# A change to a kernel

A Trainium2 kernel in raw Bass. Each change is traced through the code before it is run; then its result is given, and at the end why.

## The inputs

From the reference program:

~~~python
kernel_name = 'mk_decoder_postln_d1_seqx_r8_c02a98'
~~~

The reference program's inputs, by name, type and shape:

~~~text
x: float32 [16, 128, 256]
ctx_2048: float32 [16, 128, 256]
mask_SxS2_bc0: bool [128, 128]
mask_BxS2_bk0: bool [16, 128]
L0_attn_wq_a: float32 [256, 192]
L0_attn_q_a_ln_w: float32 [192]
L0_attn_wq_b: float32 [192, 3072]
L0_attn_wkv_a: float32 [256, 128]
L0_attn_kv_a_ln_w: float32 [64]
L0_attn_wkv_b: float32 [64, 4096]
L0_attn_wo: float32 [2048, 256]
L0_xattn_Wq: float32 [256, 256]
L0_xattn_bq: float32 [256]
L0_xattn_Wk: float32 [64, 256]
L0_xattn_bk: float32 [64]
L0_xattn_Wv: float32 [64, 256]
L0_xattn_bv: float32 [64]
L0_xattn_Wo: float32 [256, 256]
L0_xattn_bo: float32 [256]
L0_ffn_w_router: float32 [256, 8]
L0_ffn_w_fc: float32 [8, 256, 256]
L0_ffn_w_proj: float32 [8, 256, 256]
~~~

## The kernel

This version passes the check below. Parts that the changes do not touch are left out, as marked.

~~~python
from contextlib import ExitStack
import numpy as np
import concourse.bass as bass
from concourse import mybir
F32 = mybir.dt.float32
F32R = mybir.dt.float32r
BF16 = mybir.dt.bfloat16
U8 = mybir.dt.uint8
U32 = mybir.dt.uint32
ALU = mybir.AluOpType
ACT = mybir.ActivationFunctionType
AX = mybir.AxisListType
B, S, D = 16, 128, 256
KT_D = D // 128
H, QL, KL, DR, DN, DV = 16, 192, 64, 64, 128, 128
QB = QL - 128
HC = 4
NCA = H // HC
XH, G, HD = 32, 8, 8
NCX = XH // HC
HALF = G // 2
SLOT = HALF * HD
E, TOPK = 8, 2
TC = 4
NCH = B // TC
# ... lines 26 to 29 left out
def decoder_layer(nc, io):
    with ExitStack() as ctx:
# ... lines 32 to 35 left out
        def sem(name):
            return ctx.enter_context(nc.semaphore(name))
# ... lines 38 to 52 left out
        carry = sb("carry", [128, 1])
# ... lines 54 to 57 left out
        wfcl = sb("wfcl", [128, KT_D, E, D], F32R)
# ... lines 59 to 72 left out
        wr = sb("wr", [128, KT_D, E])
        wfch = sb("wfch", [128, KT_D, E, D], F32R)
        wfc = stage1[:].rearrange("p (k e d) -> p k e d", k=KT_D, e=E)
        wpj = stage2[:].rearrange("p (e k c) -> p e k c", e=E, k=KT_D)
# ... lines 77 to 99 left out
        Pa = sb("Pa", [128, 2, 512])
# ... lines 101 to 144 left out
        wa = loaded("wa", [128, KT_D, 320])
        xw = loaded("xw", [128, KT_D, 640])
        setup_only.close()
        x2c = sb("x2c", [128, TC, D])
        x2T = sb("x2T", [128, KT_D, TC * 128])
        x2Th = sb("x2Th", [128, KT_D, TC * 128], F32R)
        x2Tl = sb("x2Tl", [128, KT_D, TC * 128], F32R)
        lg = sb("lg", [128, TC, E])
        top = sb("top", [128, TC, E])
        topi = sb("topi", [128, TC, E], U32)
        topf = sb("topf", [128, TC, 2])
        dd = sb("dd", [128, TC])
        p2e = sb("p2e", [128, TC])
        p2d = sb("p2d", [128, TC])
        pr = sb("pr", [128, TC, 2])
        oh1 = sb("oh1", [128, TC, E])
        oh2 = sb("oh2", [128, TC, E])
        wt = sb("wt", [128, TC, E])
# ... lines 163 to 168 stand in the diff
        rs3 = sb("rs3", [128, TC])
        qb, ob = ps("qb"), ps("ob")
        sa = [ps("sa0"), ps("sa1")]
        mb, xo = ps("mb"), ps("xo")
        sx = [ps("sx0"), ps("sx1")]
# ... lines 174 to 180 left out
        wf_ok = sem("wf_ok")
# ... lines 182 to 185 left out
        d_x2 = sem("d_x2")
# ... lines 187 to 201 left out
        v_qT = sem("v_qT")
# ... lines 203 to 207 left out
        a_pT = sem("a_pT")
# ... lines 209 to 214 left out
        v_l1 = sem("v_l1")
# ... lines 216 to 237 left out
        b_pT = sem("b_pT")
# ... lines 239 to 243 left out
        q_y = sem("q_y")
        w_l2 = sem("w_l2")
        g_l2 = sem("g_l2")
# ... lines 247 to 252 stand in the diff
        f_v = sem("f_v")
        f_p2 = sem("f_p2")
        f_h = sem("f_h")
        f_r = sem("f_r")
        f_sq = sem("f_sq")
        f_y = sem("f_y")
        f_ac = sem("f_ac")
        f_ln = sem("f_ln")
        f_gl = sem("f_gl")
        f_st = sem("f_st")
        def there(i):
            return not isinstance(i, int) or 0 <= i < B
        def have(eng, s, i, per, k):
            if there(i):
                eng.wait_ge(s, i * per + k)
        def freed(eng, s, i, per, k):
            have(eng, s, i - 1, per, k)
        def mla_chunk(j, c):
            return j + c // NCA, c % NCA
        def xat_chunk(x, c):
            return x + c // NCX, c % NCX
        def pipeline(eng, step):
            for j in range(-1, LOOP_FROM):
                step(j)
            with eng.Fori(LOOP_FROM, B - 2) as j:
# ... lines 278 to 289 stand in the diff
        @block.sync
        def _(sp):
            def bc(ap, n):
                return ap.partition_broadcast(128)
            loads = [
                (ident[:], io["c_ident"]), (causal[:], io["c_causal"]), (cosine[:], io["c_cos"]),
                (wa[:], io["wa"].rearrange("(k p) n -> p k n", p=128)),
                (qln[:], io["qln"]), (kvln[:], bc(io["kvln"], KL)),
                (sine[:], io["c_sin"]), (groupsel[:], io["c_groupsel"]), (eidx[:], io["c_eidx"]),
                (wqnT, io["wqnT"]), (stage3[:, 0:2048].rearrange("p (k h c) -> p k h c", k=2, h=H), io["wkvT"]),
                (wpe, io["wpe"]), (wo_s, io["wo"].rearrange("(h p) c -> p h c", p=128)),
                (xw[:], io["xw"].rearrange("(k p) n -> p k n", p=128)),
                (bqkv[:], bc(io["bqkv"], 384)), (bo[:], bc(io["bo"], D)),
                (ssmask8[:], io["ssmask"]), (wr[:], io["wr"].rearrange("(k p) n -> p k n", p=128)),
            ]
            assert len(loads) == n_setup
            for dst, src in loads:
                sp.dma_start(dst, src).then_inc(d_ld, 16)
            def load_xT(i):
                freed(sp, a_xs, i, 2, 2)
                sp.dma_start(xT[:], io["xT"][:, :, bass.ds(i * S, S)]).then_inc(d_x, 16)
            def load_x_res(i):
                freed(sp, v_l1, i, 3, 1)
                sp.dma_start(x_res[:], io["x"][i]).then_inc(d_xr, 16)
            def load_ctx(i):
                freed(sp, b_xs, i, 2, 1)
                freed(sp, w_xs, i, 2, 1)
                sp.dma_start(ctxT[:], io["ctxT"][:, :, bass.ds(i * S, S)]).then_inc(d_c, 16)
            def load_pad(i):
                freed(sp, w_cm, i, 1, 1)
                sp.dma_start(pad8[:], io["padmask"][i].partition_broadcast(128)).then_inc(d_p, 16)
            def store_x2(i):
# ... lines 322 to 327 stand in the diff
                if there(j): load_ctx(j)
                if there(j): load_pad(j)
                if isinstance(j, int) and j == -1:
# ... lines 331 to 349 stand in the diff
        def _(pe):
            pe.wait_ge(c_ok, N_CONST)
            for n in range(NCA):
                if n >= 2:
                    pe.wait_ge(s_lo, 2 * (n - 2) + 2)
                bank = sa[n % 2]
                for j in range(HC):
                    h = HC * n + j
                    pe.matmul(bank[:, j * KL:(j + 1) * KL], wqnT[:, h, 0:128], wkT[:, h, :], start=True, stop=True)
                    last = pe.matmul(bank[:, 256 + j * KL:256 + (j + 1) * KL], wqnT[:, h, 128:256], wkT[:, h, :],
                                     start=True, stop=True)
                last.then_inc(s_p, 1)
                if n >= 2:
                    pe.wait_ge(s_hi, 3 * (n - 2) + 3)
                bank = sx[n % 2]
                for j in range(HC):
                    h = HC * n + j
                    last = pe.matmul(bank[64 * (j % 2):64 * (j % 2) + 64, (j // 2) * D:(j // 2 + 1) * D],
                                     wvT[:, h, :], wo_s[:, h, :], start=True, stop=True)
                last.then_inc(s_p, 1)
# ... lines 370 to 372 left out
            def split_matmul(out, terms):
                for k, (w, m) in enumerate(terms):
                    last = pe.matmul(out, w, m, start=(k == 0), stop=(k == len(terms) - 1))
                return last
            def mla_latents(i):
                have(pe, a_xs, i, 2, 2)
                freed(pe, a_oT, i, NCA, 1)
                terms = []
                for k in range(KT_D):
                    terms += [(xTh[:, k, :], wah[:, k, :]), (xTh[:, k, :], wal[:, k, :]), (xTl[:, k, :], wah[:, k, :])]
                split_matmul(ob[:, 0:320], terms).then_inc(p_a, 1)
            def mla_latents_T(i):
# ... lines 385 to 389 left out
                pe.transpose(qb[:, 256:384], kvn[:], ident[:]).then_inc(p_aT, 1)
# ... lines 391 to 399 left out
            def mla_query_T(i, n):
                have(pe, g_rp, i, 2 * NCA, 2 * n + 2)
                for j in range(HC):
                    last = pe.transpose(qb[:, j * 128:(j + 1) * 128], Qs[:, j, :], ident[:])
                last.then_inc(p_qT, 1)
            def mla_scores(i, n):
# ... lines 406 to 410 left out
                bank = sa[n % 2]
# ... lines 412 to 416 left out
            def mla_probs_T(i, n):
                have(pe, a_ex, i, NCA, n + 1)
                for j in range(HC):
                    last = pe.transpose(sa[n % 2][:, j * 128:(j + 1) * 128], Pa[:, n % 2, j * 128:(j + 1) * 128], ident[:])
                last.then_inc(p_pT, 1)
            def mla_values(i, n):
# ... lines 423 to 431 left out
                for j in range(HC):
                    last = pe.matmul(ob[:, j * 65:(j + 1) * 65], PTa[:, n % 2, j * 128:(j + 1) * 128], kv[:],
                                     start=True, stop=True)
                last.then_inc(p_pv, 1)
            def mla_out_T(i, n):
                have(pe, v_o, i, NCA, n + 1)
                for k in range(2):
                    last = pe.transpose(ob[:, k * 128:(k + 1) * 128],
# ... lines 440 to 444 left out
            def xat_x_T(i):
                have(pe, v_x1, i, 1, 1)
                have(pe, w_l2, i - 2, 3, 1)
                for k in range(KT_D):
                    last = pe.transpose(mb[:, k * 128:(k + 1) * 128], x1[:, k * 128:(k + 1) * 128], ident[:])
                last.then_inc(q_xT, 1)
            def xat_qkv(i):
                have(pe, b_xs, i, 2, 2)
                have(pe, w_xs, i, 2, 2)
                for lo, hi, t0 in ((0, 256, 0), (256, 384, 2)):
                    terms = []
# ... lines 456 to 458 left out
                    last = split_matmul(mb[:, lo:hi], terms)
                last.then_inc(q_qkv, 1)
            def xat_keys_T(i):
                have(pe, b_ar, i, 2, 2)
                have(pe, g_ar, i, 2, 1)
                for k in range(2):
                    last = pe.transpose(mb[:, k * 128:(k + 1) * 128],
                                        karr[:, k].rearrange("p a b c -> p (a b c)"), ident[:])
                last.then_inc(q_kT, 1)
            def xat_queries_T(i, half):
# ... lines 469 to 473 left out
                for r in range(HC):
                    last = pe.transpose(mb[:, r * 128:(r + 1) * 128],
                                        qarr[:, half * HC + r].rearrange("p a b -> p (a b)"), ident[:])
                last.then_inc(q_qx, 1)
            def xat_scores(i, n):
# ... lines 479 to 487 left out
                bank = sx[n % 2]
# ... lines 489 to 491 left out
            def xat_probs_T(i, n):
                have(pe, b_ex, i, NCX, n + 1)
                for j in range(HC):
                    last = pe.transpose(sx[n % 2][:, j * 128:(j + 1) * 128], Px[:, n % 2, j * 128:(j + 1) * 128], ident[:])
                last.then_inc(q_pT, 1)
            def xat_values(i, n):
# ... lines 498 to 501 left out
                for j in range(HC):
                    c = (n * HC + j) * (HD + 1)
                    last = pe.matmul(xo[:, c:c + HD + 1], PTx[:, n % 2, j * 128:(j + 1) * 128],
                                     vx[:, (n // HC) * HALF + j, :], start=True, stop=True)
                last.then_inc(q_pv, 1)
            def xat_out_T(i):
                have(pe, w_o, i, 3, 3)
                have(pe, b_qx, i + 1, 2, 2)
                for k in range(KT_D):
                    last = pe.transpose(mb[:, k * 128:(k + 1) * 128],
                                        Ox[:, k * 16:(k + 1) * 16, :].rearrange("p h c -> p (h c)"), ident[:])
                last.then_inc(q_oT, 1)
            def xat_project(i):
                have(pe, b_oT, i, 1, 1)
                have(pe, w_oT, i, 1, 1)
                terms = []
                for k in range(KT_D):
                    terms += [(OTxh[:, k, :], xwh[:, k, 384:640]), (OTxh[:, k, :], xwl[:, k, 384:640]),
                              (OTxl[:, k, :], xwh[:, k, 384:640])]
                split_matmul(mb[:, 0:D], terms).then_inc(q_y, 1)
            def piece(x, c):
                if there(xat_chunk(x, c + 2)[0]): xat_scores(*xat_chunk(x, c + 2))
                if there(xat_chunk(x, c + 1)[0]): xat_probs_T(*xat_chunk(x, c + 1))
# ... lines 525 to 530 stand in the diff
                    piece(j - 2, 2 * n)
                    if n == 0 and there(j - 3): xat_out_T(j - 3)
                    if n == 1 and there(j - 1): xat_x_T(j - 1)
                    if n == 3 and there(j - 1): xat_queries_T(j - 1, 1)
# ... lines 535 to 538 left out
                    if n == 0 and there(j - 3): xat_project(j - 3)
                    if n == 1 and there(j - 1): xat_qkv(j - 1)
                    if there(j): mla_out_T(j, n)
                    if there(mla_chunk(j, n + 2)[0]): mla_query_T(*mla_chunk(j, n + 2))
# ... lines 543 to 589 stand in the diff
            act.activation(identb[:], ident[:], ACT.Copy).then_inc(c_ok, 1)
            act.activation(causalb[:], causal[:], ACT.Copy).then_inc(c_ok, 1)
            act.activation(wah[:], wa[:], ACT.Copy).then_inc(c_ok, 1)
            act.activation(xwh[:], xw[:], ACT.Copy).then_inc(c_ok, 1)
            act.activation(ssmask[:], ssmask8[:], ACT.Copy, scale=-BIG).then_inc(c_ok, 1)
            for k in range(2):
                act.activation(WQh[:, k, :, 0:DR], wpe[:, k], ACT.Copy, scale=qln[:, k:k + 1]).then_inc(c_ok, 1)
            for n in range(NCA):
                hs = slice(HC * n, HC * n + HC)
                act.wait_ge(s_p, 2 * n + 1)
                for k in range(2):
                    act.activation(WQh[:, k, hs, DR:128],
                                   sa[n % 2][:, k * 256:(k + 1) * 256].rearrange("p (h c) -> p h c", h=HC),
                                   ACT.Copy, scale=qln[:, k:k + 1]).then_inc(s_hi, 1)
                act.wait_ge(s_p, 2 * n + 2)
                act.activation(VO[:, 2 * n:2 * n + 2, :], sx[n % 2][:].rearrange("p (k c) -> p k c", k=2), ACT.Copy)\
                   .then_inc(s_hi, 1)
            def mla_split(i):
                have(act, d_x, i, 16, 16)
                freed(act, p_a, i, 1, 1)
                act.activation(xTh[:], xT[:], ACT.Copy).then_inc(a_xs, 1)
            def mla_squares(i):
                have(act, p_a, i, 1, 1)
                freed(act, g_rs, i, 2, 2)
                act.activation(sqj[:], ob[:, 0:QL], ACT.Square, scale=float(QL ** -0.5), accum_out=ms[:, 0:1]).then_inc(a_sq, 1)
# ... lines 615 to 617 left out
            def mla_latents_take(i):
                have(act, p_aT, i, 1, 1)
                act.activation(qAh[:], qb[:, 0:128], ACT.Copy).then_inc(a_aT, 1)
                act.activation(qBs[:], qb[:, 128:256], ACT.Copy).then_inc(a_aT, 1)
                act.activation(KT[:], qb[:, 256:384], ACT.Copy).then_inc(a_aT, 1)
            def mla_query_take(i, n):
                have(act, p_q, i, NCA, n + 1)
                act.activation(Qs[:].rearrange("p h c -> p (h c)"), qb[:], ACT.Copy).then_inc(a_q, 1)
            def mla_exp(i, n):
                have(act, v_sub, i, NCA, n + 1)
                act.activation(Pa[:, n % 2, :], Pa[:, n % 2, :], ACT.Exp, scale=MLA_SCALE).then_inc(a_ex, 1)
            def mla_probs_take(i, n):
# ... lines 630 to 634 left out
                act.activation(PTa[:, n % 2, :], sa[n % 2][:], ACT.Copy).then_inc(a_pT, 1)
# ... lines 636 to 639 left out
            def xat_split_ctx(i):
                have(act, d_c, i, 16, 16)
                freed(act, q_qkv, i, 1, 1)
                act.activation(xch[:, 2:4, :], ctxT[:], ACT.Copy).then_inc(b_xs, 1)
            def xat_split_x(i):
                have(act, q_xT, i, 1, 1)
                act.activation(xch[:, 0:2, :].rearrange("p k t -> p (k t)"), mb[:, 0:256], ACT.Copy).then_inc(b_xs, 1)
            def xat_arrange_hi(i):
                have(act, w_qkv, i, 1, 1)
                freed(act, q_qx, i, 2, 2)
                act.activation(qarr[:, :, 0:2, :].bitcast(F32R),
                               qkv[:, 0:256].rearrange("p (n c) -> p n c", n=NCX).unsqueeze(2).to_broadcast([128, NCX, 2, SLOT]),
                               ACT.Copy).then_inc(b_ar, 1)
                act.activation(karr[:, :, :, 0, :].bitcast(F32R),
                               qkv[:, 256:320].rearrange("p (n c) -> p n c", n=2).unsqueeze(2).to_broadcast([128, 2, 2, SLOT]),
                               ACT.Copy).then_inc(b_ar, 1)
            def xat_queries_take(i, half):
                have(act, q_qx, i, 2, half + 1)
                freed(act, q_s, i, NCX, (half + 1) * HC)
                act.activation(QX[:, half * HC:(half + 1) * HC, :].rearrange("p n t -> p (n t)"), mb[:], ACT.Copy)\
                   .then_inc(b_qx, 1)
            def xat_exp(i, n):
                have(act, w_sub, i, NCX, n + 1)
                act.activation(Px[:, n % 2, :], Px[:, n % 2, :], ACT.Exp, scale=XAT_SCALE).then_inc(b_ex, 1)
            def xat_probs_take(i, n):
                have(act, q_pT, i, NCX, n + 1)
                if n >= 2:
                    have(act, q_pv, i, NCX, n - 1)
                else:
                    freed(act, q_pv, i, NCX, n + NCX - 1)
                act.activation(PTx[:, n % 2, :], sx[n % 2][:], ACT.Copy).then_inc(b_pT, 1)
            def xat_out_take(i):
                have(act, q_oT, i, 1, 1)
# ... lines 673 to 678 stand in the diff
                    if there(xat_chunk(j - 2, 2 * n + 2)[0]): xat_exp(*xat_chunk(j - 2, 2 * n + 2))
                    if n == 0 and there(j - 3): xat_out_take(j - 3)
                    if n == 1 and there(j - 1): xat_split_x(j - 1)
# ... lines 682 to 686 left out
                    if n == 0 and there(j + 1): mla_squares(j + 1)
                    if n == 1 and there(j - 1): xat_arrange_hi(j - 1)
                    if n == 2 and there(j - 1): xat_queries_take(j - 1, 0)
# ... lines 690 to 712 stand in the diff
            dve.memset(zero[:], 0.0).then_inc(c_ok, 1)
            dve.memset(rms_eps[:], RMS_EPS).then_inc(c_ok, 1)
            dve.memset(ln_eps[:], LN_EPS).then_inc(c_ok, 1)
# ... lines 716 to 718 left out
            dve.tensor_tensor(stage3[:, 0:2048].rearrange("p (h c) -> p h c", c=KL),
                              stage3[:, 0:2048].rearrange("p (h c) -> p h c", c=KL),
                              kvln[:].unsqueeze(1).to_broadcast([128, 2 * H, KL]), ALU.mult).then_inc(c_ok, 1)
# ... lines 722 to 724 left out
            for k in range(2):
                dve.scalar_tensor_tensor(WQl[:, k, :, 0:DR], wpe[:, k], qln[:, k:k + 1], f32(WQh[:, k, :, 0:DR]),
                                         ALU.mult, ALU.subtract).then_inc(c_lo, 1)
            for n in range(NCA):
                hs = slice(HC * n, HC * n + HC)
# ... lines 730 to 735 left out
            def mla_split(i):
                have(dve, a_xs, i, 2, 1)
                dve.tensor_tensor(xTl[:], xT[:], f32(xTh[:]), ALU.subtract).then_inc(a_xs, 1)
            def mla_normalise(i):
# ... lines 740 to 743 left out
                dve.tensor_scalar(qraw[:], ob[:, 128:QL], rstd[:, 0:1], None, ALU.mult).then_inc(v_qk, 1)
                dve.tensor_tensor(kc[:], ob[:, 256:320], cosine[:], ALU.mult).then_inc(v_qk, 1)
                dve.tensor_tensor(ks[:].rearrange("p (a c) -> p a c", a=2),
                                  ob[:, 256:320].rearrange("p (a c) -> p a c", a=2)[:, ::-1, :],
                                  sine[:].rearrange("p (a c) -> p a c", a=2), ALU.mult).then_inc(v_qk, 1)
                dve.tensor_scalar(qn[:, 0:128], ob[:, 0:128], rstd[:, 0:1], None, ALU.mult).then_inc(v_qk, 1)
                dve.tensor_scalar(kvn[:, 64:128], ob[:, QL:QL + KL], rstd[:, 1:2], None, ALU.mult).then_inc(v_qk, 1)
            def mla_latents_lo(i):
                have(dve, a_aT, i, 3, 3)
                dve.tensor_tensor(qAl[:], qb[:, 0:128], f32(qAh[:]), ALU.subtract).then_inc(v_aT, 1)
            def mla_rotate_sine(i, n):
# ... lines 755 to 759 left out
                dve.tensor_tensor(rsin[:].rearrange("p h (a c) -> p h a c", a=2),
                                  Qs[:, :, 0:DR].rearrange("p h (a c) -> p h a c", a=2)[:, :, ::-1, :],
                                  sine[:].rearrange("p (a c) -> p a c", a=2).unsqueeze(1).to_broadcast([128, HC, 2, DR // 2]),
                                  ALU.mult).then_inc(v_rp, 1)
            def mla_query_T_take(i, n):
# ... lines 765 to 769 left out
                dve.tensor_copy(QT[:], qb[:]).then_inc(v_qT, 1)
            def mla_max(i, n):
# ... lines 772 to 776 left out
                bank = sa[n % 2][:].rearrange("p (h s) -> p h s", h=HC)
                dve.tensor_reduce(mxa[:], bank, AX.X, ALU.max).then_inc(v_mx, 1)
# ... lines 779 to 821 left out
            def xat_mask(i):
                have(dve, d_p, i, 16, 16)
                freed(dve, q_s, i, NCX, NCX)
                dve.scalar_tensor_tensor(comb[:], pad8[:], -BIG, ssmask[:], ALU.mult, ALU.add).then_inc(w_cm, 1)
            def xat_keys(i, half):
                have(dve, q_kT, i, 1, 1)
                freed(dve, q_s, i, NCX, (half + 1) * HC)
                dve.tensor_tensor(KX[:, half], mb[:, half * 128:(half + 1) * 128].unsqueeze(1).to_broadcast([128, HALF, 128]),
                                  groupsel[:].unsqueeze(2).to_broadcast([128, HALF, 128]), ALU.mult).then_inc(w_kx, 1)
            def xat_max(i, n):
# ... lines 832 to 834 left out
                bank = sx[n % 2][:].rearrange("p (h s) -> p h s", h=HC)
                dve.tensor_reduce(mxx[:, n, :], bank, AX.X, ALU.max).then_inc(w_mx, 1)
# ... lines 837 to 839 left out
            def xat_out_norm(i):
                have(dve, q_pv, i, NCX, NCX)
                o = xo[:, 0:XH * (HD + 1)].rearrange("p (h c) -> p h c", h=XH)
                dve.scalar_tensor_tensor(den[:].unsqueeze(2), mxx[:, NCX - 1, 0:1].unsqueeze(1).to_broadcast([128, XH, 1]), -BIG / 2,
                                         o[:, :, HD:HD + 1], ALU.is_gt, ALU.mult).then_inc(w_o, 1)
# ... lines 845 to 854 left out
            def xat_norm_stats(i):
# ... lines 856 to 858 left out
                dve.tensor_tensor(r2[:], x1b[:], mb[:, 0:D], ALU.add).then_inc(w_l2, 1)
                have(dve, w_l2, i, 3, 1)
                dve.bn_stats(st2[:], r2[:]).then_inc(w_l2, 1)
# ... lines 862 to 864 left out
                dve.bn_aggr(mv2[:], st2[:]).then_inc(w_l2, 1)
            def xat_norm(i):
                have(dve, g_l2, i, 2, 2)
                freed(dve, d_x2, i, 16, 16)
                dve.tensor_scalar(x2[:], r2[:], mv2[:, 0:1], rs2[:], ALU.subtract, ALU.mult).then_inc(w_x2, 1)
            def step(j):
                for n in range(NCA):
# ... lines 872 to 887 left out
                        xat_keys(j - 1, 1)
                        xat_mask(j - 1)
                    if n == 3 and there(j - 2): xat_out_norm(j - 2)
# ... lines 891 to 944 stand in the diff
                dve.wait_ge(f_ln, c * F_LN + TC)
# ... lines 946 to 958 stand in the diff
            def power(dst, var, tmp, eps, s, i, per=2):
                gp.tensor_tensor(tmp, var, eps.to_broadcast(list(tmp.shape)), ALU.add).then_inc(s, 1)
                gp.wait_ge(s, i * per + 1)
# ... lines 962 to 966 left out
            def mla_rest(i):
                have(gp, v_qk, i, 5, 3)
                freed(gp, p_aT, i, 1, 1)
                gp.tensor_tensor(kvn[:, 0:64], kc[:], ks[:], ALU.add).then_inc(g_qk, 1)
# ... lines 971 to 973 left out
            def mla_keep_values(i):
                have(gp, v_qk, i, 5, 5)
                freed(gp, p_pv, i, NCA, NCA)
                gp.tensor_tensor(kv[:, 0:KL], kvn[:, 64:128], zero[:].to_broadcast([128, KL]), ALU.add).then_inc(g_kv, 1)
            def mla_rotate(i, n):
# ... lines 979 to 983 left out
                gp.tensor_tensor(Qs[:, :, 0:DR], rcos[:], rsin[:], ALU.add).then_inc(g_rp, 1)
# ... lines 985 to 988 left out
            def xat_keep(i):
                have(gp, v_x1, i, 1, 1)
                freed(gp, g_xb, i, 1, 1)
                gp.tensor_tensor(x1k[:], x1[:], zero[:].to_broadcast([128, D]), ALU.add).then_inc(g_x1, 1)
            def xat_keep_biased(i):
                have(gp, g_x1, i, 1, 1)
                freed(gp, w_l2, i, 3, 1)
                gp.tensor_tensor(x1b[:], x1k[:], bo[:], ALU.add).then_inc(g_xb, 1)
            def xat_arrange_lo(i):
# ... lines 998 to 1001 left out
                gp.tensor_tensor(qarr[:, :, 2:4, :],
                                 qkv[:, 0:256].rearrange("p (n c) -> p n c", n=NCX).unsqueeze(2).to_broadcast([128, NCX, 2, SLOT]),
                                 qarr[:, :, 0:2, :], ALU.subtract).then_inc(g_ar, 1)
            def xat_keep_values(i):
                have(gp, w_qkv, i, 1, 1)
                freed(gp, q_pv, i, NCX, NCX)
                gp.tensor_tensor(vx[:, :, 0:HD], qkv[:, 320:384].rearrange("p (g d) -> p g d", g=G),
                                 zero[:].unsqueeze(2).to_broadcast([128, G, HD]), ALU.add).then_inc(g_vx, 1)
            def xat_norm(i):
                have(gp, w_l2, i, 3, 3)
                freed(gp, w_x2, i, 1, 1)
                power(rs2[:], mv2[:, 1:2], ve2[:], ln_eps[:], g_l2, i)
            def step(j):
                for n in range(NCA):
# ... lines 1016 to 1019 left out
                    if n == 2 and there(j - 1): xat_arrange_lo(j - 1)
                    if there(mla_chunk(j, n + 2)[0]): mla_rotate(*mla_chunk(j, n + 2))
                    if n == 0 and there(j - 3): xat_norm(j - 3)
# ... lines 1023 to 1045 stand in the diff
    a = {k: np.asarray(v) for k, v in inputs.items()}
    x, ctx = a["x"], a["ctx_2048"]
    wq_b = a["L0_attn_wq_b"].reshape(QL, H, DN + DR)
    wkv_b = a["L0_attn_wkv_b"].reshape(KL, H, DN + DV)
    rest = slice(128, QL)
# ... lines 1051 to 1057 left out
    def tokens_last(v):
        return v.reshape(B * S, KT_D, 128).transpose(2, 1, 0)
# ... lines 1060 to 1088 left out
    io = {k: nc.dram_tensor(f"in_{k}", v.shape, mybir.dt.from_np(v.dtype), kind="ExternalInput").ap()
          for k, v in arrays.items()}
    io["out"] = nc.dram_tensor("out_x", (B, S, D), F32, kind="ExternalOutput").ap()
# ... lines 1092 to 1094 left out
~~~

## The check

Each version is built for the chip and then run in the instruction-level simulator with its race detector on. The run must end, and the outputs must be finite and agree with the reference within bounds. A version can fail by a data race, a semaphore race, a deadlock, NaN or inf, wrong values, a read of memory that it has not written, or a refusal by the build. The simulator fills memory that was never written with NaN and refuses most reads of bytes that still belong to an earlier tile. The race detector takes semaphore waits and drains, with what follows from them, as order. Queue order serves between TensorE's matmuls and transposes, except in the row-tile case below; on another engine it does not order a compute instruction's write after an earlier compute instruction's read, whatever the distance. It also counts as data races, when nothing orders them, two engines on one PSUM bank and 32-partition quadrant, reads included; two matmuls from different row tiles of one tiling mode into one bank and quadrant; and two Pool instructions in which different Q7 cores both read or both write the same 16 partitions, the cores being counted from each operand's start partition. A wait on an engine's compute instruction covers its earlier compute instructions. Most reads of SBUF or PSUM bytes last written under another tensor's name are refused, padding included.

## Change 1, to the kernel above

~~~diff
--- before.py
+++ after.py
@@ -163,6 +163,7 @@
         hr = sb("hr", [128, 2, 512])
         h2 = sb("h2", [128, 2, KT_D, 512])
         acc = sb("acc", [128, TC, D])
+        y3 = Pa[:].rearrange("p a (t d) -> p (a t) d", d=D)
         st3 = sb("st3", [128, TC, 6])
         mv3 = sb("mv3", [128, TC, 2])
         ve3 = sb("ve3", [128, TC])
@@ -247,6 +248,7 @@
         w_x2 = sem("w_x2")
         f_ld = sem("f_ld")
         f_T = sem("f_T")
+        f_ev = sem("f_ev")
         f_hi = sem("f_hi")
         f_lo = sem("f_lo")
         f_lg = sem("f_lg")
@@ -278,12 +280,31 @@
                 step(j)
             for j in range(B - 2, B + 3):
                 step(j)
+        def phase_b_begins(j, n):
+            return isinstance(j, int) and (j, n) == (B, 0)
+        def early_expert(j, n):
+            e = (j - B) * NCA + n - 1 if isinstance(j, int) else -1
+            return [e] if 0 <= e < E else []
+        def first(c):
+            return isinstance(c, int) and c == 0
+        def final(c):
+            return isinstance(c, int) and c == NCH - 1
+        def prepare_at(c):
+            return E - 1 if first(c) else E - 3
+        def route_at(c):
+            return E - 1 if first(c) else E - 2
+        def chunks(eng, expert):
+            with eng.Fori(1, NCH - 1) as c:
+                for e in range(E):
+                    expert(c, e)
+            for e in range(E):
+                expert(NCH - 1, e)
         def earlier(eng, s, c, per, k):
             if not isinstance(c, int) or (c == 0 and k > 0):
                 eng.wait_ge(s, c * per + k)
         LOOP_FROM = 4
         N_CONST, N_LO = 14, 4
-        F_V, F_LN, F_AC = 13, 3 * TC, 1 + TC * E
+        F_V, F_LN, F_AC = 13, 3 * TC, TC * E
         n_setup = 18
         SETUP = 16 * n_setup
         block = ctx.enter_context(nc.Block())
@@ -322,6 +343,8 @@
                 have(sp, w_x2, i, 1, 1)
                 sp.dma_start(x2_hbm[i], x2[:]).then_inc(d_x2, 16)
             def step(j):
+                if phase_b_begins(j, 0): load_chunk(0)
+                if isinstance(j, int) and j == B + 1: load_chunk(1)
                 if there(j + 2): load_xT(j + 2)
                 if there(j): load_x_res(j)
                 if there(j - 3): store_x2(j - 3)
@@ -331,19 +354,20 @@
                     sp.wait_ge(s_p, 2 * NCA)
                     sp.dma_start(wfc, io["wfc"]).then_inc(wf_ld, 16)
                     sp.dma_start(wpj, io["wpj"]).then_inc(wf_ld, 16)
-            load_xT(0)
-            pipeline(sp, step)
-            sp.wait_ge(d_x2, 16 * B)
             def load_chunk(c):
+                if not first(c):
+                    sp.wait_ge(f_ac, c * F_AC + (TC - F_AC))
+                sp.wait_ge(d_x2, 16 * min(B, TC * (c + 1)) if isinstance(c, int) else 16 * B)
                 sp.dma_start(x2c[:], x2_hbm[bass.ds(c * TC, TC)].rearrange("t p d -> p t d")).then_inc(f_ld, 16)
             def store_chunk(c):
                 sp.wait_ge(f_ln, c * F_LN + F_LN)
-                sp.dma_start(io["out"][bass.ds(c * TC, TC)].rearrange("t p d -> p t d"), acc[:]).then_inc(f_st, 16)
-            load_chunk(0)
-            with sp.Fori(1, NCH) as c:
-                sp.wait_ge(f_ac, c * F_AC + (1 - F_AC))
-                load_chunk(c)
-                store_chunk(c - 1)
+                sp.dma_start(io["out"][bass.ds(c * TC, TC)].rearrange("t p d -> p t d"), y3[:]).then_inc(f_st, 16)
+            load_xT(0)
+            pipeline(sp, step)
+            store_chunk(0)
+            with sp.Fori(1, NCH - 1) as c:
+                load_chunk(c + 1)
+                store_chunk(c)
             store_chunk(NCH - 1)
             sp.wait_ge(f_st, 16 * NCH)
         @block.tensor
@@ -525,6 +549,7 @@
                 if there(x): xat_values(x, c)
             def step(j):
                 for n in range(NCA):
+                    if phase_b_begins(j, n): prepare_T(0)
                     if n == 0 and there(j - 1): mla_project(j - 1)
                     if there(mla_chunk(j, n + 1)[0]): mla_scores(*mla_chunk(j, n + 1))
                     if n == 2 and there(j + 1): mla_latents_T(j + 1)
@@ -543,47 +568,66 @@
                     if n == 0 and there(j + 1): mla_latents(j + 1)
                     if n == 2 and there(j - 1): xat_queries_T(j - 1, 0)
                     if there(mla_chunk(j, n + 1)[0]): mla_probs_T(*mla_chunk(j, n + 1))
-            pipeline(pe, step)
-            pe.wait_ge(wf_ok, 2)
-            hb, yb = [sa[0], sa[1]], [sx[0], sx[1]]
-            def chunk(c):
+                    if phase_b_begins(j, n): route(0)
+                    for e in early_expert(j, n): expert(0, e)
+            def prepare_T(c):
                 pe.wait_ge(f_ld, c * 16 + 16)
+                if isinstance(c, int) and c == 0:
+                    pe.wait_ge(a_pT, B * NCA)
+                    pe.wait_ge(wf_ok, 2)
+                elif isinstance(c, int) and c == 1:
+                    pe.wait_ge(b_pT, B * NCX)
                 for k in range(KT_D):
-                    bank = (qb, mb)[k]
+                    bank = (sa if isinstance(c, int) and c == 0 else sx)[k]
                     for t in range(TC):
                         last = pe.transpose(bank[:, t * 128:(t + 1) * 128], x2c[:, t, k * 128:(k + 1) * 128], ident[:])
                     last.then_inc(f_T, 1)
-                pe.wait_ge(f_lo, c * KT_D + KT_D)
+            def route(c):
+                pe.wait_ge(f_ev, c * KT_D + KT_D)
+                if isinstance(c, int) and c == 0:
+                    pe.wait_ge(v_qT, B * NCA)
+                elif isinstance(c, int) and c == 1:
+                    pe.wait_ge(w_l2, B * 3)
+                bank = qb if isinstance(c, int) and c == 0 else mb
                 for t in range(TC):
-                    split_matmul(ob[:, t * E:(t + 1) * E],
-                                 [(x2T[:, k, t * 128:(t + 1) * 128], wr[:, k, :]) for k in range(KT_D)])\
-                        .then_inc(f_lg, 1)
-                def hidden(e):
-                    for m in range(2):
-                        earlier(pe, f_r, c, 2 * E, 2 * (e - 1) + m + 1)
-                        terms = []
-                        for k in range(KT_D):
-                            w = slice(m * 128, (m + 1) * 128)
-                            terms += [(wfch[:, k, e, w], x2Th[:, k, :]), (wfcl[:, k, e, w], x2Th[:, k, :]),
-                                      (wfch[:, k, e, w], x2Tl[:, k, :])]
-                        split_matmul(hb[m][:], terms).then_inc(f_h, 1)
-                def project(e):
-                    pe.wait_ge(f_sq, c * (2 * E) + (2 * e + 2))
-                    for q in range(2):
-                        earlier(pe, f_ac, c, F_AC, (e - 1) * TC + 2 * q + 3 - (e == 0))
-                        for u in range(2):
-                            t = 2 * q + u
-                            last = split_matmul(yb[q][:, u * D:(u + 1) * D],
-                                                [(h2[:, e % 2, k, t * 128:(t + 1) * 128], wpj[:, e, k, :]) for k in range(KT_D)])
-                        last.then_inc(f_y, 1)
-                hidden(0)
-                for e in range(E):
-                    if e + 1 < E:
-                        hidden(e + 1)
-                    project(e)
-            chunk(0)
-            with pe.Fori(1, NCH) as c:
-                chunk(c)
+                    last = split_matmul(bank[:, t * E:(t + 1) * E],
+                                        [(x2T[:, k, t * 128:(t + 1) * 128], wr[:, k, :]) for k in range(KT_D)])
+                last.then_inc(f_lg, 1)
+            def hidden(c, e):
+                if e == 0:
+                    pe.wait_ge(f_lo, c * KT_D + KT_D)
+                for m in range(2):
+                    earlier(pe, f_r, c, 2 * E, 2 * (e - 1) + m + 1)
+                    terms = []
+                    for k in range(KT_D):
+                        w = slice(m * 128, (m + 1) * 128)
+                        terms += [(wfch[:, k, e, w], x2Th[:, k, :]), (wfcl[:, k, e, w], x2Th[:, k, :]),
+                                  (wfch[:, k, e, w], x2Tl[:, k, :])]
+                    split_matmul(sa[m][:], terms).then_inc(f_h, 1)
+            def project(c, e):
+                if isinstance(c, int) and (c, e) == (0, 0):
+                    pe.wait_ge(f_v, 1)
+                    pe.wait_ge(v_l1, B * 3)
+                pe.wait_ge(f_sq, c * (2 * E) + (2 * e + 2))
+                for q in range(2):
+                    earlier(pe, f_ac, c, F_AC, (e - 1) * TC + 2 * q + 2)
+                    for u in range(2):
+                        t = 2 * q + u
+                        last = split_matmul((qb, ob)[q][:, u * D:(u + 1) * D],
+                                            [(h2[:, e % 2, k, t * 128:(t + 1) * 128], wpj[:, e, k, :]) for k in range(KT_D)])
+                    last.then_inc(f_y, 1)
+            def expert(c, e):
+                if e == 0:
+                    if not first(c): project(c - 1, E - 1)
+                    hidden(c, 0)
+                else:
+                    hidden(c, e)
+                    project(c, e - 1)
+                if e == prepare_at(c) and not final(c): prepare_T(c + 1)
+                if e == route_at(c) and not final(c): route(c + 1)
+            pipeline(pe, step)
+            chunks(pe, expert)
+            project(NCH - 1, E - 1)
         @block.scalar
         def _(act):
             act.wait_ge(d_ld, SETUP)
@@ -673,6 +717,7 @@
                 act.activation(OTxh[:].rearrange("p k t -> p (k t)"), mb[:, 0:256], ACT.Copy).then_inc(b_oT, 1)
             def step(j):
                 for n in range(NCA):
+                    if phase_b_begins(j, n): prepare_T(0)
                     if n == 2 and there(j + 1): mla_latents_take(j + 1)
                     if there(xat_chunk(j - 2, 2 * n + 1)[0]): xat_probs_take(*xat_chunk(j - 2, 2 * n + 1))
                     if there(mla_chunk(j, n + 1)[0]): mla_exp(*mla_chunk(j, n + 1))
@@ -690,23 +735,35 @@
                     if there(mla_chunk(j, n + 1)[0]): mla_probs_take(*mla_chunk(j, n + 1))
                     if n == 3 and there(j): xat_split_ctx(j)
                     if n == 3 and there(j + 2): mla_split(j + 2)
+                    if phase_b_begins(j, n): route(0)
+                    for e in early_expert(j, n): expert(0, e)
+            def prepare_T(c):
+                for k in range(KT_D):
+                    act.wait_ge(f_T, c * KT_D + (k + 1))
+                    if k == 0 and not first(c):
+                        act.wait_ge(f_lo, c * KT_D)
+                    bank = (sa if isinstance(c, int) and c == 0 else sx)[k]
+                    act.activation(x2T[:, k, :], bank[:], ACT.Copy).then_inc(f_ev, 1)
+            def route(c):
+                act.wait_ge(f_v, c * F_V + 3)
+                act.activation(p2e[:], dd[:], ACT.Exp).then_inc(f_p2, 1)
+            def split(c):
+                act.wait_ge(f_ev, c * KT_D + KT_D)
+                if not first(c):
+                    act.wait_ge(f_h, c * (2 * E))
+                for k in range(KT_D):
+                    act.activation(x2Th[:, k, :], x2T[:, k, :], ACT.Copy).then_inc(f_hi, 1)
+            def expert(c, e):
+                if e == 0: split(c)
+                for m in range(2):
+                    act.wait_ge(f_h, c * (2 * E) + (2 * e + m + 1))
+                    earlier(act, f_sq, c, 2 * E, 2 * (e - 1) + m + 1)
+                    act.activation(hr[:, m, :], sa[m][:], ACT.Relu).then_inc(f_r, 1)
+                if e == prepare_at(c) and not final(c): prepare_T(c + 1)
+                if e == E - 1 and not final(c): route(c + 1)
             mla_split(0)
             pipeline(act, step)
-            def chunk(c):
-                for k in range(KT_D):
-                    act.wait_ge(f_T, c * KT_D + (k + 1))
-                    act.activation(x2T[:, k, :], (qb, mb)[k][:], ACT.Copy).then_inc(f_hi, 1)
-                    act.activation(x2Th[:, k, :], (qb, mb)[k][:], ACT.Copy).then_inc(f_hi, 1)
-                act.wait_ge(f_v, c * F_V + 3)
-                act.activation(p2e[:], dd[:], ACT.Exp).then_inc(f_p2, 1)
-                for e in range(E):
-                    for m in range(2):
-                        act.wait_ge(f_h, c * (2 * E) + (2 * e + m + 1))
-                        earlier(act, f_sq, c, 2 * E, 2 * (e - 1) + m + 1)
-                        act.activation(hr[:, m, :], sa[m][:], ACT.Relu).then_inc(f_r, 1)
-            chunk(0)
-            with act.Fori(1, NCH) as c:
-                chunk(c)
+            chunks(act, expert)
         @block.vector
         def _(dve):
             dve.memset(mhalf[:], -0.5).then_inc(c_ok, 1)
@@ -891,54 +948,61 @@
                     if there(mla_chunk(j, n + 2)[0]): mla_query_T_take(*mla_chunk(j, n + 2))
                     if n == 3 and there(j): xat_split_ctx(j)
                     if n == 3 and there(j + 2): mla_split(j + 2)
-            mla_split(0)
-            pipeline(dve, step)
-            def chunk(c):
-                def after(k):
-                    dve.wait_ge(f_v, c * F_V + k)
+                    if phase_b_begins(j, n):
+                        route(0)
+                        route_weights(0)
+                    for e in early_expert(j, n): expert(0, e)
+            def after(c, k):
+                dve.wait_ge(f_v, c * F_V + k)
+            def split(c):
                 for k in range(KT_D):
-                    dve.wait_ge(f_hi, c * (2 * KT_D) + (2 * k + 2))
+                    dve.wait_ge(f_hi, c * KT_D + (k + 1))
                     dve.tensor_tensor(x2Tl[:, k, :], x2T[:, k, :], f32(x2Th[:, k, :]), ALU.subtract).then_inc(f_lo, 1)
-                dve.wait_ge(f_lg, c * TC + TC)
-                dve.tensor_copy(lg[:].rearrange("p t e -> p (t e)"), ob[:, 0:TC * E]).then_inc(f_v, 1)
-                after(1)
-                if not isinstance(c, int):
-                    dve.wait_ge(f_st, c * 16)
-                dve.tensor_copy(acc[:], x2c[:]).then_inc(f_ac, 1)
+            def route(c):
+                dve.wait_ge(f_lg, c + 1)
+                bank = qb if isinstance(c, int) and c == 0 else mb
+                dve.tensor_copy(lg[:].rearrange("p t e -> p (t e)"), bank[:, 0:TC * E]).then_inc(f_v, 1)
+                after(c, 1)
+                dve.tensor_copy(carry[:], lg[:, 0, 0:1])
                 for t in range(TC):
                     last = dve.max(top[:, t, :], lg[:, t, :])
                 last.then_inc(f_v, 1)
-                after(2)
+                after(c, 2)
                 dve.tensor_tensor(dd[:].unsqueeze(2), top[:, :, 1:2], top[:, :, 0:1], ALU.subtract).then_inc(f_v, 1)
                 for t in range(TC):
                     last = dve.max_index(topi[:, t, :], top[:, t, :], lg[:, t, :])
                 last.then_inc(f_v, 1)
-                after(4)
+            def route_weights(c):
+                after(c, 4)
                 dve.tensor_copy(topf[:], topi[:, :, 0:2]).then_inc(f_v, 1)
                 dve.wait_ge(f_p2, c + 1)
                 dve.tensor_scalar(p2d[:], p2e[:], 1.0, None, ALU.add).then_inc(f_v, 1)
-                after(6)
+                after(c, 6)
                 dve.reciprocal(pr[:, :, 0:1].rearrange("p t a -> p (t a)"), p2d[:]).then_inc(f_v, 1)
-                after(7)
+                after(c, 7)
                 dve.tensor_tensor(pr[:, :, 1:2].rearrange("p t a -> p (t a)"), p2e[:],
                                   pr[:, :, 0:1].rearrange("p t a -> p (t a)"), ALU.mult).then_inc(f_v, 1)
-                after(8)
+                after(c, 8)
                 for oh, a in ((oh1, 0), (oh2, 1)):
                     dve.tensor_tensor(oh[:], eidx[:].unsqueeze(1).to_broadcast([128, TC, E]),
                                       topf[:, :, a:a + 1].to_broadcast([128, TC, E]), ALU.is_equal).then_inc(f_v, 1)
-                after(10)
+                after(c, 10)
                 for oh, a in ((oh1, 0), (oh2, 1)):
                     dve.tensor_tensor(oh[:], oh[:], pr[:, :, a:a + 1].to_broadcast([128, TC, E]), ALU.mult).then_inc(f_v, 1)
-                after(12)
+            def route_sum(c):
+                after(c, 12)
                 dve.tensor_tensor(wt[:], oh1[:], oh2[:], ALU.add).then_inc(f_v, 1)
-                after(13)
-                for e in range(E):
-                    for t in range(TC):
-                        if t % 2 == 0:
-                            dve.wait_ge(f_y, c * (2 * E) + (2 * e + t // 2 + 1))
-                        dve.wait_ge(f_ac, c * F_AC + (1 if e == 0 else (e - 1) * TC + t + 2))
-                        dve.scalar_tensor_tensor(acc[:, t, :], (sx[0], sx[1])[t // 2][:, (t % 2) * D:(t % 2 + 1) * D],
-                                                 wt[:, t, e:e + 1], acc[:, t, :], ALU.mult, ALU.add).then_inc(f_ac, 1)
+                after(c, 13)
+            def accumulate(c, e):
+                for t in range(TC):
+                    if t % 2 == 0:
+                        dve.wait_ge(f_y, c * (2 * E) + (2 * e + t // 2 + 1))
+                    if e > 0:
+                        dve.wait_ge(f_ac, c * F_AC + ((e - 1) * TC + t + 1))
+                    dve.scalar_tensor_tensor(acc[:, t, :], (qb, ob)[t // 2][:, (t % 2) * D:(t % 2 + 1) * D],
+                                             wt[:, t, e:e + 1], (x2c if e == 0 else acc)[:, t, :], ALU.mult, ALU.add)\
+                       .then_inc(f_ac, 1)
+            def norm_stats(c):
                 dve.wait_ge(f_ac, c * F_AC + F_AC)
                 for t in range(TC):
                     dve.bn_stats(st3[:, t, :], acc[:, t, :]).then_inc(f_ln, 1)
@@ -946,13 +1010,32 @@
                 dve.tensor_copy(carry[:], st3[:, 0, 0:1])
                 for t in range(TC):
                     dve.bn_aggr(mv3[:, t, :], st3[:, t, :]).then_inc(f_ln, 1)
+            def norm(c):
                 dve.wait_ge(f_gl, c * 2 + 2)
+                if not first(c):
+                    dve.wait_ge(f_st, c * 16)
                 for t in range(TC):
-                    dve.tensor_scalar(acc[:, t, :], acc[:, t, :], mv3[:, t, 0:1], rs3[:, t:t + 1],
+                    dve.tensor_scalar(y3[:, t, :], acc[:, t, :], mv3[:, t, 0:1], rs3[:, t:t + 1],
                                       ALU.subtract, ALU.mult).then_inc(f_ln, 1)
-            chunk(0)
-            with dve.Fori(1, NCH) as c:
-                chunk(c)
+            def expert(c, e):
+                if e == 0:
+                    split(c)
+                    if not first(c):
+                        accumulate(c - 1, E - 1)
+                        norm_stats(c - 1)
+                else:
+                    if e == 1:
+                        if not first(c): norm(c - 1)
+                        route_sum(c)
+                    accumulate(c, e - 1)
+                if e == route_at(c) and not final(c): route(c + 1)
+                if e == E - 1 and not final(c): route_weights(c + 1)
+            mla_split(0)
+            pipeline(dve, step)
+            chunks(dve, expert)
+            accumulate(NCH - 1, E - 1)
+            norm_stats(NCH - 1)
+            norm(NCH - 1)
         @block.gpsimd
         def _(gp):
             gp.wait_ge(c_ok, N_CONST)
@@ -1023,23 +1106,24 @@
                     if n == 0 and there(j + 1): mla_rstd(j + 1)
                     if n == 3 and there(j - 1): xat_keep_values(j - 1)
                     if n == 3 and there(j + 1): mla_keep_values(j + 1)
+                    for e in early_expert(j, n): expert(0, e)
                 if isinstance(j, int) and j == 0:
                     gp.wait_ge(wf_ld, 32)
                     gp.tensor_copy(wfch[:], wfc).then_inc(wf_ok, 1)
                     gp.wait_ge(wf_ok, 1)
                     gp.tensor_tensor(wfcl[:], wfc, f32(wfch[:]), ALU.subtract).then_inc(wf_ok, 1)
-            pipeline(gp, step)
-            def chunk(c):
-                for e in range(E):
-                    for m in range(2):
-                        gp.wait_ge(f_r, c * (2 * E) + (2 * e + m + 1))
-                        earlier(gp, f_y, c, 2 * E, 2 * (e - 1))
-                        gp.tensor_tensor(h2[:, e % 2, m, :], hr[:, m, :], hr[:, m, :], ALU.mult).then_inc(f_sq, 1)
+            def norm(c):
                 gp.wait_ge(f_ln, c * F_LN + 2 * TC)
                 power(rs3[:], mv3[:, :, 1:2].rearrange("p t a -> p (t a)"), ve3[:], ln_eps[:], f_gl, c)
-            chunk(0)
-            with gp.Fori(1, NCH) as c:
-                chunk(c)
+            def expert(c, e):
+                for m in range(2):
+                    gp.wait_ge(f_r, c * (2 * E) + (2 * e + m + 1))
+                    earlier(gp, f_y, c, 2 * E, 2 * (e - 1))
+                    gp.tensor_tensor(h2[:, e % 2, m, :], hr[:, m, :], hr[:, m, :], ALU.mult).then_inc(f_sq, 1)
+                if e == 0 and not first(c): norm(c - 1)
+            pipeline(gp, step)
+            chunks(gp, expert)
+            norm(NCH - 1)
 def kernel(**inputs):
     import concourse.bacc as bacc
     from concourse.bass_utils import run_bass_kernel_spmd
~~~

### Trace

1. Hunks in order.
- `y3` is a view of `Pa`: [128,2,512] becomes [128,4,256].
- New semaphore `f_ev`.
- Helpers `phase_b_begins`, `early_expert`, `first`, `final`, `prepare_at`, `route_at`, `chunks`; `F_AC` drops from 33 to 32. `earlier` stays as context.
- SP: `load_chunk(0)` and `load_chunk(1)` move into the pipeline tail, with partial `d_x2` waits; `store_chunk` reads `y3`.
- PE: `prepare_T` into sa or sx, `route` into qb or mb, `hidden` into sa, `project` into qb and ob.
- ACT: evacuation with `f_ev`, `split` with `f_hi`, relu, `route` exp.
- DVE: split, route, weights, accumulate, and norm into `y3`.
- Pool: `expert` and `norm` reordered.

2. Schedule by hand. `early_expert` gives e = (j-16)*4+n-1. At j=16, n=1,2,3 give 0,1,2; j=17 gives 3..6; j=18, n=0 gives 7. So chunk 0 runs all eight experts in the pipeline tail, and `range(B - 2, B + 3)` reaches 18. Then `chunks` runs `Fori(1, 3)`, c=1,2 as register values, and afterwards `expert(NCH - 1, e)` with the Python integer 3.

3. SP loads. Could `load_chunk(0)` read rows not yet stored? It waits `d_x2` >= 16*min(16,4)=64, and DVE `xat_norm` has `freed(dve, d_x2, i, 16, 16)`, so the stores complete one by one and 64 means the first four landed. `load_chunk(1)` waits `f_ac` >= 32+4-32=4, the end of `accumulate(0,0)`, the last reader of chunk 0's `x2c`; that sits in DVE step 16, n=2, and needs nothing SP issues later. In the loop, c=1 waits 36 and c=2 waits 68, each the end of e=0 of the preceding chunk. These hold.

4. Early PSUM use. `prepare_T(0)` waits `a_pT` >= B*NCA before writing sa; the last probs take is issued at j=15, n=2, so it can be met. `prepare_T(1)` waits `b_pT` >= B*NCX before sx. `route(0)` waits `v_qT` before qb. `project(0,0)` waits `f_v` >= 1 for qb and `v_l1` >= 3B for ob. `route(1)` waits `w_l2` >= 3B for mb. The waits stand in front of each first write.

5. DVE counters. `f_v` rises 1 (lg), 2, 3, 4, 5, 6, 7, 8, 10, 12, 13, which matches `F_V` = 13. `f_ac` rises four per expert, 32 per chunk, matching `F_AC`. Does `accumulate(c,0)` overwrite `acc` while `norm(c-1)` still reads it? `route_sum(c)` stands between and ends in `after(c, 13)`, a wait on a later DVE increment, which covers the norm reads. `wt` rewritten in `route_sum(c)`: `norm_stats(c-1)` waited for all of `f_ac` of the preceding chunk. `y3` is guarded by `f_st` >= 16c.

6. x2T, x2Th, x2Tl. `act.wait_ge(f_h, c * (2 * E))` precedes the new x2Th; x2Tl follows through `f_hi`; x2T waits `f_lo` and `f_T`, the latter behind PE's route reads. Ordered.

7. Does PE wait before it reuses sa in every chunk? The guard is `earlier(pe, f_r, c, 2 * E, 2 * (e - 1) + m + 1)`, with
`if not isinstance(c, int) or (c == 0 and k > 0): eng.wait_ge(...)`.
- c=0, e=1, m=0: k=1, waits `f_r` >= 1.
- c=1 or 2 (register): waits 16c+2(e-1)+m+1, for instance 17 for c=1, e=1, m=0.
- c=3 (integer): the first term is False, `c == 0` is False, so no wait is emitted.
Previously every c above 0 came from `Fori(1, NCH)`, so integers other than 0 never reached this helper. `chunks` now passes 3.

8. Is some other wait standing in for it? In `expert(3,0)` PE issues `project(2,7)`, then `hidden(3,0)`: sa[0] (`f_h` 49), sa[1] (`f_h` 50). `expert(3,1)` then starts directly with `hidden(3,1)`: its only other wait, `pe.wait_ge(f_lo, ...)`, is for `e == 0`. So matmuls write sa[0] again right behind. ACT reads sa[0] in `act.activation(hr[:, m, :], sa[m][:], ACT.Relu)` after `f_h` >= 49, and nothing holds PE until `f_r` reaches 49. The read of the whole bank and the rewrite of the same bank and quadrants are unordered. By the Trainium skill's PSUM page, a TensorE write and a ScalarE access in one bank and quadrant collide in hardware. The later `f_sq` wait in `project(3,0)` comes after the write, so it cannot order it.

9. Other users of `earlier` at c=3 lose their waits too. ACT no longer waits `f_sq` before rewriting `hr`, which Pool reads. Pool no longer waits `f_y` before `h2`, although its `f_r` chain may partly delay it. PE `project` writes qb and ob with no `f_ac` wait, while DVE may still read expert e-1. `project(2,7)` also receives `c - 1` = 2 as an integer. Same class of fault each time.

10. Could something stop the run earlier? Missing waits cannot cause a deadlock; increments remain complete, 16 `f_h`, 16 `f_r` and 32 `f_ac` per chunk. The new operands are SBUF/PSUM on ACT, DVE and PE, with only SBUF for Pool. `y3` keeps `Pa`'s name and is written in full before its store. Chunks 0 to 2 carry their reuse waits, apart from `project(2,7)`, which runs in the last chunk's code. Some left-out lines of the pipeline cannot be checked.

11. Weighing. The missing `f_r` wait between `hidden(3,0)` and `hidden(3,1)` exists on every schedule, and the detector judges by order. Wrong values could follow from overwritten sums, yet the race is the fault met first. The forecast is a data race on the sa banks or on qb/ob in the last chunk.

Verdict before the run: it fails with a data race (chance of passing: 4 in 100).

### Result

The version failed with a data race.

~~~text
PsumBankConflict: PSUM bank conflict (core 0): PE WRITE(qb) and the earlier DVE READ(qb) both use PSUM bank 0, partitions 0-31, and nothing orders them: the earlier instruction is DVE instruction #1284 and engine PE is only synchronized with DVE instructions through #1271.
Prior Instruction I-5988 : DVE TensorScalarPtr wait:S[f_ac]>=R[DVE_tmp_5985] out=[dt.float32@acc_set+256:[[1024, 128], [1, 256]]] in=[dt.float32@qb_set+256:[[512, 128], [1, 256]], dt.float32@wt_set+14:[[32, 128], [1, 1]], dt.float32@acc_set+256:[[1024, 128], [1, 256]]] op0=AluOpType.mult reverse0=False op1=AluOpType.add reverse1=False apply_transpose=False is_tensor_scalar_addr=False is_scalar_tensor_tensor=True is_tensor_tensor_scan=False negate_second_output=False  update:S[f_ac]++1
Current Instruction I-3093 :  PE Matmult wait:S[f_sq]>=48 out=[dt.float32@qb_set:[[512, 128], [1, 256]]] in=[dt.float32@stage2_set+3584:[[4096, 128], [1, 256]], dt.float32@h2_set+1024:[[2048, 128], [1, 128]]] start_tensor_calc=True stop_tensor_calc=False tile_size=(128, 128) tile_position=(0, 0) 
~~~

## Trying a fix

Steps 7 and 9 found this: the PE write waiting `f_sq` >= 48 is `project(2, 7)`, and DVE #1284 (`wt` offset 14, `acc` offset 256) is `accumulate(2, 6)`, t=1. Integer 2 makes `earlier` drop `f_ac` >= 90. Mending the helper restores that wait for all its callers.

~~~diff
--- before.py
+++ after.py
@@ -301,5 +301,5 @@
                 expert(NCH - 1, e)
         def earlier(eng, s, c, per, k):
-            if not isinstance(c, int) or (c == 0 and k > 0):
+            if not isinstance(c, int) or c > 0 or k > 0:
                 eng.wait_ge(s, c * per + k)
         LOOP_FROM = 4
~~~

Integers 2 and 3 now emit the same waits as register values, so sa, qb, ob, `hr` and `h2` are guarded in the last chunk; chunk 0 is unchanged. The new risk is a deadlock from the added counts, but each is reached by work issued earlier, for instance `f_ac` 94 and 96 by `accumulate(2, 7)` before `project(3, 0)`. A second fault behind the first, in the last chunk or tail, remains possible but unlikely. Chance of passing: 90 in 100.

The patched version passed the check.

The pass confirms that with the waits for integer chunks back, the last chunk is ordered and the added counts do not deadlock; the patched version was not run on a chip. The patch cures the fault. It gives up only overlap in the last chunk that the loop's chunks do not have either, and keeps the peeled chunk. Explicit waits at the call sites in `hidden`, `project` and the two `expert` functions of ACT and Pool would be another place. No run tested the waits one by one.

## Why change 1 failed

The deciding rule is that two engines may not use one PSUM bank and 32-partition quadrant without order between them. It stands in the check and in the Trainium skill's PSUM page, where a TensorE write that overlaps a VectorE read raises `PSUM_COLLISION` and can return wrong data, so the results on a chip could be wrong too (not run). Before the change every chunk above 0 came from `Fori(1, NCH)` as a register value, for which `earlier` always waits.

The trace in hindsight. Step 7 decided it, and step 9 named the writer of the reported pair. Step 8 put the sa banks first, but in PE order `project(2, 7)` stands before `hidden(3, 1)`, so qb was reported. The sa rewrite without `f_r` >= 49 is a second real hole by the code, which the run did not get to report; the patched version emits that wait, and also the `f_sq`, `f_y` and `f_ac` waits of chunk 3. Step 9 is wrong about Pool where it says that the `f_r` chain only partly delays it and counts the lost `f_y` wait as the same class of fault. Pool's `f_r` wait for expert e follows `f_h` of `hidden(3, e)`, which PE issues after the last project that read that half of `h2`, so `h2` was ordered without the `f_y` wait. Step 10's doubt about left-out pipeline lines is settled only as far as the patched version, which shares them, passed the check.

To carry over. When a loop's last trip is peeled off and called with a Python integer, evaluate every helper that branches on `isinstance(c, int)` for that integer, including calls made with c - 1, and list the waits it no longer emits. Then ask of each lost wait whether the remaining waits and the queue order still give its order.
